# A change to a kernel

A Trainium2 kernel in raw Bass. Each change is traced through the code before it is run; then its result is given, and at the end why.

## The inputs

The reference program's inputs, by name, type and shape:

~~~text
L0_attn_x: float32 [1, 2048, 256]
L0_attn_w_aq: float32 [4, 4, 256, 128]
L0_attn_w_ak: float32 [4, 256, 128]
L0_attn_w_av: float32 [4, 256, 128]
L0_attn_w_ao: float32 [4, 4, 128, 256]
L0_ffn_w_cls: float32 [64, 256]
L0_ffn_bias: float32 [64]
L0_ffn_w_gate_up: float32 [32, 256, 256]
L0_ffn_w_down: float32 [32, 128, 256]
~~~

## The kernel

This version passes the check below. Parts that the changes do not touch are left out, as marked.

~~~python
from contextlib import ExitStack
import numpy as np
import concourse.bass as bass
from concourse import mybir
F32 = mybir.dt.float32
F32R = mybir.dt.float32r
F16 = mybir.dt.float16
BF16 = mybir.dt.bfloat16
I16 = mybir.dt.int16
U32 = mybir.dt.uint32
ALU = mybir.AluOpType
ACT = mybir.ActivationFunctionType
AX = mybir.AxisListType.X
P = 128
T, M = 2048, 256
NT = T // P
MC = M // P
E, Z, K, CAP = 32, 32, 8, 128
EZ = E + Z
FF = 128
G, H, D = 4, 4, 128
SLOT_SUB = 8
SLOT_HI = CAP // SLOT_SUB
# ... lines 24 to 32 stand in the diff
NOT_CHOSEN = 1000.0
class Steps:
    def __init__(self, eng, sem):
        self.eng, self.sem, self.n = eng, sem, 0
    def __call__(self, ins):
        ins.then_inc(self.sem, 1)
# ... lines 39 to 44 stand in the diff
    c = {}
    c["ident"] = ident = sb("ident", [P, P], F32)
    c["ident16"] = ident16 = sb("ident16", [P, P], BF16)
    c["before"] = before = sb("before", [P, P], BF16)
    c["ones16"] = ones16 = sb("ones16", [P, P], BF16)
# ... lines 50 to 58 left out
    c["zeros"] = zeros = sb("zeros", [P, ROW], F32)
    made = ctx.enter_context(nc.semaphore("const_made"))
    with nc.Block() as block:
        @block.sync
        def _(sp):
            for q in range(4):
                ts = slice(q * NT // 4, (q + 1) * NT // 4)
                sp.dma_start(x[:, ts, :], x_in.rearrange("(t p) m -> p t m", p=P)[:, ts, :]).then_inc(x_loaded[q], 16)
        @block.gpsimd
        def _(pool):
# ... lines 69 to 107 left out
def layernorm(dve, v, x, x_loaded, stats, mv, small, var_ready, root_done, xn, xn_ready):
    for t in range(NT):
        if x_loaded is not None and t % (NT // 4) == 0:
            dve.wait_ge(x_loaded[t // (NT // 4)], 16)
        v(dve.bn_stats(stats[:, t, :], x[:, t, :]))
    v.done()
    for t in range(NT):
        v(dve.bn_aggr(mv[:, t, :], stats[:, t, :]))
    v.done()
    var, root, inv, tmp = (small[:, i, :] for i in range(4))
    dve.tensor_scalar(var, mv[:, :, 1], EPS_LN, None, ALU.add).then_inc(var_ready, 1)
    dve.wait_ge(root_done, 1)
    v(dve.reciprocal(inv, root))
    v.done()
    v(dve.tensor_tensor(tmp, inv, inv, ALU.mult))
    v.done()
    v(dve.tensor_tensor(tmp, tmp, var, ALU.mult))
    v.done()
    v(dve.tensor_scalar(tmp, tmp, -0.5, 1.5, ALU.mult, ALU.add))
    v.done()
    v(dve.tensor_tensor(inv, inv, tmp, ALU.mult))
    v.done()
    for t in range(NT):
        ins = dve.tensor_scalar(xn[:, t, :], x[:, t, :], mv[:, t, 0:1], inv[:, t:t + 1],
# ... lines 132 to 143 stand in the diff
    token_acc = [acc_dram[a][0:T, :].rearrange("(t p) m -> p t m", p=P) for a in range(SUMS)]
    with top:
        xt_bank = [top.enter_context(nc.psum_tensor(f"{n}_xt{i}", [P, 512], F32)) for i in range(2)]
        lg = top.enter_context(nc.psum_tensor(f"{n}_lg", [P, NT, EZ], F32))
        slot_bank = [top.enter_context(nc.psum_tensor(f"{n}_slot{i}", [P, 512], F32)) for i in range(2)]
        gu_bank = [top.enter_context(nc.psum_tensor(f"{n}_gu{i}", [P, 512], F32)) for i in range(2)]
        y_bank = [lg[:, i * HALF:i * HALF + M // EZ, :].rearrange("p t e -> p (t e)") for i in range(2)]
        rank = slot_bank[0][:, :].rearrange("p (t e) -> p t e", t=NT)
        tok_index = sb("tok_index", [P, E], U32)
        wgu = sb("wgu", [P, E, MC, 2 * FF], F32)
        wd = sb("wd", [P, E, M], F32)
        rows = sb("rows", [P, ROWS_IN, ROW], F32)
# ... lines 156 to 158 left out
        ys = sb("ys", [P, ROWS_OUT, M], F32)
        lo16 = sb("lo16", [P, E, NT], I16)
        hi16 = sb("hi16", [P, E, NT], I16)
        hot_hi = sb("hot_hi", [P, 2, EG, SLOT_HI, NT], F16)
        hot_lo = sb("hot_lo", [P, EG, SLOT_SUB, NT], F16)
        vals = sb("vals", [P, 2, EG, SLOT_SUB, NT], F16)
        picked = sb("picked", [P, SLOT_SUB, EG], F32)
# ... lines 166 to 171 stand in the diff
        bias = sb("bias", [P, EZ], F32, early)
        stats = sb("stats", [P, NT, 6], F32, early)
        mv = sb("mv", [P, NT, 2], F32, early)
        small = sb("small", [P, 9, NT], F32, early)
        xn = sb("xn", [P, NT, M], F32, early)
        xn_t = sb("xn_t", [P, MC, T], F32, early)
        score = sb("score", [P, NT, EZ], F32, early)
        biased = sb("biased", [P, NT, EZ], F32, early)
# ... lines 180 to 208 stand in the diff
            sp.dma_start(wcls_raw[:, :], w["cls"]).then_inc(w_loaded, 16)
            sp.dma_start(bias[:, :], w["bias"].rearrange("(a n) -> a n", a=1).to_broadcast([P, EZ])).then_inc(w_loaded, 16)
            sp.dma_start(row_dram[T:T + P, :], c["zeros"][:, :]).then_inc(spare_zeroed, 16)
            def fetch(i):
                es = slice(i * FETCH, (i + 1) * FETCH)
                sp.dma_start(wgu[:, es].rearrange("p e c f -> p (e c) f"),
                             w["gate_up"][es].rearrange("e (c p) f -> p (e c) f", p=P)).then_inc(fetched[i], 16)
                sp.dma_start(wd[:, es], w["down"][es].rearrange("e p m -> p e m")).then_inc(fetched[i], 16)
            fetch(0)
# ... lines 218 to 235 stand in the diff
        def _(pool):
            def gather(e):
                if e >= ROWS_IN:
                    pool.wait_ge(y_done, e - ROWS_IN + 1)
                if e % EG == 0:
                    pool.wait_ge(slots_ready, e // EG + 1)
                pool.indirect_dma_start(
# ... lines 243 to 257 stand in the diff
            for e in range(E):
                scatter(e)
                if e + ROWS_IN < E:
# ... lines 261 to 308 stand in the diff
                    act.wait_ge(act_ready, e - 1)
                nc.scalar.activation(gate[:, e % 2, :], gu_bank[e % 2][:, 0:CAP], ACT.Silu).then_inc(silu_done, 1)
# ... lines 311 to 317 stand in the diff
                if e < E:
                    silu(e)
                if e > 0:
                    weigh(e - 1)
        @block.tensor
        def _(pe):
            pe.wait_ge(w_loaded, 32)
            for ch in range(MC):
                ins = pe.transpose(lg[:, ch, :], wcls_raw[:, ch * P:(ch + 1) * P], c["ident"][0:EZ, 0:EZ])
            ins.then_inc(cls_banked, 1)
            def logits(q):
                pe.wait_ge(xt_copied, q + 1)
                for t in range(2 * q, 2 * q + 2):
                    for ch in range(MC):
                        ins = pe.matmul(lg[:, t, :], xn_t[:, ch, t * P:(t + 1) * P], wcls_t[:, ch, :],
                                        start=ch == 0, stop=ch == MC - 1)
# ... lines 334 to 341 stand in the diff
                    for ch in range(MC):
                        ins = pe.transpose(xt_bank[q % 2][:, (t * MC + ch) * P:(t * MC + ch + 1) * P],
                                           xn[:, 2 * q + t, ch * P:(ch + 1) * P], c["ident"][:, :])
                ins.then_inc(xt_banked, 1)
                if q == 1:
# ... lines 347 to 350 left out
            for h in range(2):
                ts = slice(h * HALF, (h + 1) * HALF)
                pe.wait_ge(mask_ready, h + 1)
                pe.matmul(rank[:, ts, :], c["before"][:, :], mask16[:, ts, 0:E], start=h == 0, stop=False,
                          skip_group_check=True)
                ins = pe.matmul(rank[:, ts, :], c["away16"][:, :], mask16[:, ts, 0:E], start=False, stop=False,
                                skip_group_check=True)
                for t in range(h * HALF, min((h + 1) * HALF, NT - 1)):
                    ins = pe.matmul(rank[:, t + 1:, :], c["ones16"][:, :],
                                    mask16[:, t:t + 1, 0:E].to_broadcast([P, NT - 1 - t, E]),
                                    start=False, stop=t == NT - 2, skip_group_check=True)
            ins.then_inc(rank_ready, 1)
            def pick(g):
                pe.wait_ge(group_ready, g + 1)
                if g == 1:
                    pe.wait_ge(pos_read, 1)
                if g >= 2:
                    pe.wait_ge(slots_ready, g - 1)
                for t in range(NT):
                    ins = pe.matmul(slot_bank[(g + 1) % 2][:, 0:EG * SLOT_SUB],
# ... lines 371 to 373 left out
                ins.then_inc(picked_ready, 1)
# ... lines 375 to 378 left out
            def turn(e):
                pe.wait_ge(gathered[e % ROWS_IN], 16 * (e // ROWS_IN + 1))
                if e >= 2:
                    pe.wait_ge(rt_copied, e - 1)
                for ch in range(MC):
                    ins = pe.transpose(xt_bank[e % 2][:, ch * P:(ch + 1) * P], rows[:, e % ROWS_IN, ch * P:(ch + 1) * P],
                                       c["ident"][:, :])
                ins.then_inc(rt_banked, 1)
            def gate_up(e):
                if e % FETCH == 0:
                    pe.wait_ge(fetched[e // FETCH], 32)
# ... lines 390 to 392 left out
                for half in range(2):
                    for ch in range(MC):
                        ins = pe.matmul(gu_bank[e % 2][:, half * CAP:(half + 1) * CAP],
                                        wgu[:, e, ch, half * FF:(half + 1) * FF], rows_t[:, e % 2, ch, :],
                                        start=ch == 0, stop=ch == MC - 1)
                ins.then_inc(gu_banked, 1)
# ... lines 399 to 408 left out
            for e in range(E + 1):
                if e < E:
                    gate_up(e)
                if e + 1 < E:
# ... lines 413 to 415 left out
                for g in range(2, NG):
                    if e == PICK_AT[g]:
                        pick(g)
                    if e == PLACE_AT[g]:
                        place(g)
# ... lines 421 to 454 stand in the diff
            def choose(h):
                hs = slice(h * HALF, (h + 1) * HALF)
                dve.wait_ge(logits_ready, h + 1)
                v(dve.tensor_reduce(big[:, hs], lg[:, hs, :], AX, ALU.max))
                v.done()
                dve.tensor_tensor(biased[:, hs, :], lg[:, hs, :], over(big[:, hs], EZ), ALU.subtract).then_inc(shifted, 1)
                dve.wait_ge(exp_done, h + 1)
                v(dve.tensor_reduce(den[:, hs], score[:, hs, :], AX, ALU.add))
# ... lines 463 to 470 stand in the diff
                for t in range(h * HALF, (h + 1) * HALF):
                    v(dve.max(top8[:, t, :], biased[:, t, :]))
                v.done()
                for t in range(h * HALF, (h + 1) * HALF):
# ... lines 475 to 504 stand in the diff
            v(dve.tensor_scalar(lo16[:, :, :], pos16[:, :, :], SLOT_SUB - 1, None, ALU.bitwise_and))
            v.done()
            v(dve.tensor_tensor(hi16[:, :, :], pos16[:, :, :], lo16[:, :, :], ALU.subtract))
            v.done()
            def mark_hi(g):
                es = slice(g * EG, (g + 1) * EG)
                if g >= 2:
                    dve.wait_ge(picked_ready, g - 1)
                v(dve.tensor_tensor(hot_hi[:, g % 2],
                                    hi16[:, es, :].unsqueeze(2).to_broadcast([P, EG, SLOT_HI, NT]),
                                    c["iota_hi"][:, :, :].unsqueeze(1).to_broadcast([P, EG, SLOT_HI, NT]), ALU.is_equal))
            def mark_lo(g):
                es = slice(g * EG, (g + 1) * EG)
# ... lines 518 to 521 left out
                dve.tensor_tensor(vals[:, g % 2], hot_lo[:, :, :, :],
                                  c["token"][:, :].unsqueeze(1).unsqueeze(1).to_broadcast([P, EG, SLOT_SUB, NT]),
                                  ALU.mult).then_inc(group_ready, 1)
                dve.wait_ge(group_ready, g + 1)
            def spread_out(g):
                dve.wait_ge(picked_ready, g + 1)
                v(dve.tensor_tensor(picked[:, :, :], slot_bank[(g + 1) % 2][:, 0:EG * SLOT_SUB].rearrange("p (e b) -> p b e", e=EG),
                                    c["own"][:, :].unsqueeze(1).to_broadcast([P, SLOT_SUB, EG]), ALU.mult))
                v.done()
                v(dve.tensor_reduce(summed[:, :], picked[:, :, :], AX, ALU.add))
                v.done()
                dve.tensor_tensor(spread[:, :, :], summed[:, :].unsqueeze(1).to_broadcast([P, SLOT_HI, SLOT_SUB]),
                                  c["same_hi"][:, :].unsqueeze(2).to_broadcast([P, SLOT_HI, SLOT_SUB]),
                                  ALU.mult).then_inc(spread_ready, 1)
            def index(g):
                dve.wait_ge(slots_banked, g + 1)
                got = slot_bank[(g + 1) % 2][:, 256:256 + EG]
                v(dve.tensor_scalar(filler[:, :], got, 0.0, c["spare"][:, :], ALU.is_equal, ALU.mult))
                v.done()
                dve.scalar_tensor_tensor(tok_index[:, g * EG:(g + 1) * EG], got, -1.0, filler[:, :],
# ... lines 542 to 550 stand in the diff
            def copy_rows(e):
                dve.wait_ge(rt_banked, e + 1)
                if e >= 2:
                    dve.wait_ge(gu_banked, e - 1)
                dve.tensor_copy(rows_t[:, e % 2], xt_bank[e % 2][:, 0:M].rearrange("p (c s) -> p c s", c=MC)).then_inc(rt_copied, 1)
            def gated(e):
                dve.wait_ge(silu_done, e + 1)
                if e >= 2:
                    dve.wait_ge(y_banked, e - 1)
                dve.tensor_tensor(act_t[:, e % 2, :], gate[:, e % 2, :], gu_bank[e % 2][:, CAP:2 * CAP],
                                  ALU.mult).then_inc(act_ready, 1)
            copy_rows(0)
            for e in range(E):
# ... lines 564 to 569 stand in the diff
                    if e == PICK_AT[g] - 1:
                        mark_lo(g)
                    if e == PLACE_AT[g] - 1:
# ... lines 573 to 587 stand in the diff
CHUNKS = NB * BLOCKS * (BLOCKS + 1) // 2
ITEMS = CHUNKS
ADDS = 2 * BLOCKS
SLOTS = 3
FLUSH = 1
LAG = 2
ROWS = NB * BLOCKS
def cut(sizes, first=0):
    return [range(first + sum(sizes[:q]), first + sum(sizes[:q + 1])) for q in range(len(sizes))]
BESIDE = (1, 1, 2, 4)
BESIDE_EDGE = (2, 1, 1, 1, 2, 1, 1, 1, 2, 1, 1, 2)
GROUPS = [cut((1, 1, 1, 1)), cut((2, 2, 2, 2)), cut((3, 3, 3, 3)), cut((3, 3, 2, 0), sum(BESIDE))]
STATS = 8
def chunk_no(a, ch):
    return sum(r // NB + 1 for r in range(a)) + ch
def item_no(i, j):
    return NB * i * (i + 1) // 2 + j
def head_plan():
    plan = []
    waiting = {"E": [], "N": [], "V": []}
    def flush_exp(n):
        for _ in range(min(n, len(waiting["E"]))):
            plan.append(waiting["E"].pop(0))
    def scores(a, nxt=0):
# ... lines 612 to 618 left out
        waiting["E"] += [("E", (a, ch), nxt) for ch in range(a // NB + 1)]
        waiting["N"].append(("N", (a,), nxt))
    def value(n):
        for _ in range(n):
# ... lines 623 to 627 left out
    def items(i, js):
        for m, j in enumerate(js):
# ... lines 630 to 633 left out
            if waiting["E"]:
# ... lines 635 to 653 left out
    saved = {k: list(v) for k, v in waiting.items()}
    def tail(kind):
        plan.clear()
        for k in waiting:
            waiting[k] = list(saved[k])
# ... lines 659 to 673 left out
        before = None
        at = 0
# ... lines 676 to 713 left out
        return list(plan)
    return body, {kind: tail(kind) for kind in ("next", "edge", "last")}
def opening_plan():
# ... lines 717 to 725 left out
    plan += [("U", (ch,), 0) for ch in range(BLOCKS)]
    plan += [("XV", (ch,), 0) for ch in range(BLOCKS)]
    plan += [("S", (q, 0), 0) for q in range(NB)]
    plan += [("E", (q, 0), 0) for q in range(NB)]
    plan += [("N", (q,), 0) for q in range(NB)]
# ... lines 731 to 737 stand in the diff
    def sem(name):
        return top.enter_context(nc.semaphore(f"at_{name}"))
    body, tails = head_plan()
    uses = {kind: bank_uses(body + tail) for kind, tail in tails.items()}
    last = [("T", (BLOCKS - 1, ROWS - 1)), ("R", (BLOCKS - 1, 0)), ("R", (BLOCKS - 1, 1))]
    assert all(len(u) % SLOTS == 0 and u[-SLOTS:] == last for u in uses.values())
    with top:
        s_bank = [top.enter_context(nc.psum_tensor(f"at_s{i}", [P, BW], F32)) for i in range(BLOCKS)]
        t_bank = [top.enter_context(nc.psum_tensor(f"at_t{i}", [P, BW], F32)) for i in range(SLOTS)]
        o_bank = top.enter_context(nc.psum_tensor("at_o", [P, BW], F32))
# ... lines 748 to 751 left out
        cos = sb("cos", [P, T], F32)
        sin = sb("sin", [P, T], F32)
# ... lines 754 to 761 left out
        wo_raw = sb("wo_raw", [P, M], F32)
        wo = sb("wo", [P, 2, M], F32R)
# ... lines 764 to 767 left out
        early = ExitStack()
        xn = sb("xn", [P, NT, M], F32, early)
        stats = sb("stats", [P, NT, 6], F32, early)
        mv = sb("mv", [P, NT, 2], F32, early)
        small = sb("small", [P, 4, NT], F32, early)
        early.close()
        prob = [sb("prob0", [P, NB, (BLOCKS - 1) * BW], F32), sb("prob1", [P, NB, BLOCKS * BW], F32)]
        step_v, var_ready, root_done, xn_ready, xt_banked, xt_hi, xt_lo = map(
            sem, ("step_v", "var_ready", "root_done", "xn_ready", "xt_banked", "xt_hi", "xt_lo"))
        tables_loaded, wq_loaded, wkv_loaded, wo_loaded = map(sem, ("tables_loaded", "wq_loaded", "wkv_loaded", "wo_loaded"))
        wq_split, wkv_split, wo_split, split_hi = map(sem, ("wq_split", "wkv_split", "wo_split", "split_hi"))
        x_banked, x_swapped, x_cos, x_sin, x_turned, x_hi, x_lo = map(
            sem, ("x_banked", "x_swapped", "x_cos", "x_sin", "x_turned", "x_hi", "x_lo"))
        u_banked, u_copied, v_banked, v_hi, v_lo = map(sem, ("u_banked", "u_copied", "v_banked", "v_hi", "v_lo"))
        s_banked, max_part, max_ready, exp_done, sum_part, inv_ready = map(
            sem, ("s_banked", "max_part", "max_ready", "exp_done", "sum_part", "inv_ready"))
        t_banked, t_hi, t_lo, pv_done, o_hi, o_lo, r_banked = map(
            sem, ("t_banked", "t_hi", "t_lo", "pv_done", "o_hi", "o_lo", "r_banked"))
        r_added = sem("r_added")
        XG = BLOCKS * (1 + H)
        def walk(eng, steps):
# ... lines 789 to 793 left out
            with eng.Fori(0, H - 1) as h:
# ... lines 795 to 801 left out
        def wait_bank(eng, kind, step, hh):
            n = uses[kind].index(step) - SLOTS
            before, back = (uses[kind][n], 0) if n >= 0 else (last[n], 1)
            if before[0] == "T":
                eng.wait_ge(t_lo, (hh - back) * ITEMS + item_no(*before[1]) + 2)
            else:
                eng.wait_ge(r_added, (hh - back) * ADDS + 2 * before[1][0] + before[1][1] + 3)
# ... lines 809 to 814 left out
        block = top.enter_context(nc.Block())
        @block.sync
        def _(sp):
            sp.dma_start(cos[:, :], cos_dram).then_inc(tables_loaded, 16)
            sp.dma_start(sin[:, :], sin_dram).then_inc(tables_loaded, 16)
            def load_kv(which, g):
                sp.dma_start(wkv_raw[:, :, :], w[which][g].rearrange("(c p) d -> p c d", p=P)).then_inc(wkv_loaded, 16)
            def load_q(hh):
                sp.dma_start(wq_raw[:, :, :], w["q"].rearrange("g h (c p) d -> (g h) p c d", p=P)[hh]).then_inc(wq_loaded, 16)
            def load_o(hh):
                sp.dma_start(wo_raw[:, :], w["o"].rearrange("g h d m -> (g h) d m")[hh]).then_inc(wo_loaded, 16)
# ... lines 826 to 831 stand in the diff
                sp.wait_ge(wq_split, hh + 1)
                load_q(hh + 1)
                sp.wait_ge(wo_split, hh + 1)
                load_o(hh + 1)
            with sp.Fori(0, G - 1) as g:
                with sp.Fori(0, H) as h:
                    load_next(g * H + h)
                sp.wait_ge(wkv_split, 2 * g + 2)
                load_kv("k", g + 1)
                sp.wait_ge(wkv_split, 2 * g + 3)
                load_kv("v", g + 1)
            with sp.Fori(0, H - 1) as h:
                load_next((G - 1) * H + h)
        @block.gpsimd
        def _(pool):
            pool.wait_ge(tables_loaded, 32)
            def steps(plan, kind, hh, g, h):
                for what, which, nxt in plan:
                    if what == "X":
                        n = chunk_at(kind, which[0], which[1], g, h, nxt)
                        r = which[1] % 2
                        cs = slice(which[1] * BW, (which[1] + 1) * BW)
                        pool.wait_ge(x_swapped, 2 * (n + 1))
                        pool.tensor_tensor(swapped[:, r, :], swapped[:, r, :], sin[:, cs], ALU.mult).then_inc(x_sin, 1)
                        pool.wait_ge(x_sin, n + 1)
                        pool.wait_ge(x_cos, n + 1)
                        pool.tensor_tensor(turned[:, r, :], turned[:, r, :], swapped[:, r, :], ALU.add).then_inc(x_turned, 1)
            walk(pool, steps)
        @block.scalar
        def _(act):
            act.wait_ge(var_ready, 1)
            nc.scalar.activation(small[:, 1, :], small[:, 0, :], ACT.Sqrt).then_inc(root_done, 1)
            for q in range(NT // 2):
                act.wait_ge(xt_banked, q + 1)
# ... lines 866 to 913 left out
        def _(pe):
            for q in range(NT // 2):
# ... lines 916 to 918 left out
                for t in range(2):
                    for ch in range(MC):
                        ins = pe.transpose(s_bank[q % BLOCKS][:, (t * MC + ch) * P:(t * MC + ch + 1) * P],
                                           xn[:, 2 * q + t, ch * P:(ch + 1) * P], c["ident"][:, :])
                ins.then_inc(xt_banked, 1)
            pe.wait_ge(xt_lo, NT // 2)
            PAIRS = ((0, 0), (0, 1), (1, 0))
            def steps(plan, kind, hh, g, h):
                for what, which, nxt in plan:
                    if what == "X":
# ... lines 929 to 941 left out
                        for m, (wi, xi) in enumerate(PAIRS):
                            for mc in range(MC):
                                ins = pe.matmul(s_bank[ch][:, :], ws[:, wi, mc, :], xt[:, xi, mc, ch * BW:(ch + 1) * BW],
                                                start=m == 0 and mc == 0, stop=m == 2 and mc == MC - 1)
                        ins.then_inc(x_banked, 1)
                    elif what == "U":
# ... lines 948 to 952 left out
                        for m, (wi, xi) in enumerate(PAIRS):
                            for mc in range(MC):
                                ins = pe.matmul(s_bank[ch][:, :], wkv[:, wi, mc, :], xt[:, xi, mc, ch * BW:(ch + 1) * BW],
                                                start=m == 0 and mc == 0, stop=m == 2 and mc == MC - 1)
                        ins.then_inc(u_banked, 1)
                    elif what == "XV":
                        ch, = which
                        pe.wait_ge(u_copied, (g + nxt) * BLOCKS + ch + 1)
                        for t in range(NB):
                            ins = pe.transpose(s_bank[ch][:, t * P:(t + 1) * P], vt[:, (ch * NB + t) * P:(ch * NB + t + 1) * P],
                                               c["ident"][:, :])
                        ins.then_inc(v_banked, 1)
                    elif what == "S":
# ... lines 966 to 979 left out
                        for m, (qi, ki) in enumerate(PAIRS):
                            ins = pe.matmul(out, qt[:, qi, a * P:(a + 1) * P], kt[:, ki, ch * BW:ch * BW + width],
                                            start=m == 0, stop=m == 2 and ch < i)
                        if ch == i:
                            ins = pe.matmul(score_bank(a, ch)[:, width - P:width], c["ident16"][:, :], c["future"][:, :],
                                            start=False, stop=True)
                        ins.then_inc(s_banked, 1)
                    elif what == "T":
# ... lines 988 to 992 left out
                        for r in range(max(j - NB * i, 0), NB):
                            ins = pe.transpose(bank[:, r * P:(r + 1) * P],
                                               prob[i % 2][:, r, j * P:(j + 1) * P], c["ident"][:, :])
                        ins.then_inc(t_banked, 1)
                    elif what == "V":
# ... lines 998 to 1005 left out
                        for m, (vi, pi) in enumerate(PAIRS):
                            ins = pe.matmul(o_bank[:, c0:], vv[:, vi, j, :], pt[:, slot, pi, c0:],
                                            start=m == 0 and j == 0, stop=m == 2 and j == NB * (i + 1) - 1)
                        ins.then_inc(pv_done, 1)
                    elif what == "R":
# ... lines 1011 to 1017 left out
                        for t in range(2):
                            tt = half * 2 + t
                            for m, (oi, wi) in enumerate(PAIRS):
                                ins = pe.matmul(bank[:, t * M:(t + 1) * M], ot[:, oi, tt * P:(tt + 1) * P],
                                                wo[:, wi, :], start=m == 0, stop=m == 2)
                        ins.then_inc(r_banked, 1)
            walk(pe, steps)
        @block.vector
        def _(dve):
            v = Steps(dve, step_v)
            dve.engine_nop().then_inc(o_lo, 1)
            dve.engine_nop().then_inc(r_banked, 1)
            dve.engine_nop().then_inc(t_lo, 1)
            dve.engine_nop().then_inc(r_added, 2)
            dve.engine_nop().then_inc(x_hi, 2)
            dve.engine_nop().then_inc(x_lo, 2)
            layernorm(dve, v, x, None, stats, mv, small, var_ready, root_done, xn, xn_ready)
            for q in range(NT // 2):
                dve.wait_ge(xt_hi, q + 1)
                cols = slice(q * 2 * P, (q + 1) * 2 * P)
                dve.tensor_tensor(xt[:, 1, :, cols].rearrange("p c (t j) -> p t c j", t=2),
                                  s_bank[q % BLOCKS][:, :].rearrange("p (t c j) -> p t c j", t=2, c=MC),
                                  xt[:, 0, :, cols].bitcast(F32).rearrange("p c (t j) -> p t c j", t=2),
                                  ALU.subtract).then_inc(xt_lo, 1)
            def split(parts, raw, done, count):
                dve.tensor_copy(parts[:, 0], raw).then_inc(split_hi, 1)
                dve.wait_ge(split_hi, count)
                dve.tensor_tensor(parts[:, 1], raw, parts[:, 0].bitcast(F32), ALU.subtract).then_inc(done, 1)
            def steps(plan, kind, hh, g, h):
                for what, which, nxt in plan:
# ... lines 1048 to 1070 left out
                    elif what == "X":
# ... lines 1072 to 1076 left out
                        dve.tensor_tensor(turned[:, r, :], s_bank[which[1]][:, :], cos[:, cs], ALU.mult).then_inc(x_cos, 1)
                    elif what == "Y":
# ... lines 1079 to 1082 left out
                        dve.tensor_tensor(dst[:, 1, cs], turned[:, which[1] % 2, :], dst[:, 0, cs].bitcast(F32),
                                          ALU.subtract).then_inc(x_lo, 1)
                    elif what == "XV":
                        ch, = which
                        dve.wait_ge(v_hi, (g + nxt) * BLOCKS + ch + 1)
                        dve.tensor_tensor(vv[:, 1, ch * NB:(ch + 1) * NB, :], s_bank[ch][:, :].rearrange("p (t d) -> p t d", t=NB),
                                          vv[:, 0, ch * NB:(ch + 1) * NB, :].bitcast(F32), ALU.subtract).then_inc(v_lo, 1)
                    elif what == "S":
# ... lines 1091 to 1096 left out
                        ins = dve.tensor_reduce(out, score_bank(a, ch)[:, 0:width], AX, ALU.max, negate=n == 1)
                        ins.then_inc(max_part if n > 1 else max_ready, 1)
# ... lines 1099 to 1102 left out
                    elif what == "N":
# ... lines 1104 to 1108 left out
                        if n > 1:
                            dve.tensor_reduce(row_sum[:, st, 0:1], row_sum[:, st, 0:n], AX, ALU.add).then_inc(sum_part, 1)
                            dve.wait_ge(sum_part, (hh + nxt) * (ROWS - NB) + a - NB + 1)
                        dve.reciprocal(inv_sum[:, a:a + 1], row_sum[:, st, 0:1]).then_inc(inv_ready, 1)
                    elif what == "T":
# ... lines 1114 to 1117 left out
                        dve.tensor_tensor(pt[:, slot, 1, c0:], t_bank[bank_of(kind, (what, which))][:, c0:],
                                          pt[:, slot, 0, c0:].bitcast(F32), ALU.subtract).then_inc(t_lo, 1)
                    elif what == "O":
                        dve.wait_ge(o_hi, hh * BLOCKS + which[0] + 1)
                        dve.tensor_tensor(ot[:, 1, :], o_bank[:, :], ot[:, 0, :].bitcast(F32), ALU.subtract).then_inc(o_lo, 1)
                    elif what == "R":
# ... lines 1124 to 1129 left out
                        for t in range(2):
                            ins = dve.scalar_tensor_tensor(x[:, tt + t, :], bank[:, t * M:(t + 1) * M], inv_sum[:, tt + t:tt + t + 1],
                                                           x[:, tt + t, :], ALU.mult, ALU.add)
                        ins.then_inc(r_added, 1)
            walk(dve, steps)
def program(nc, x_in, w_aq, w_ak, w_av, w_ao, w_cls, bias, w_gate_up, w_down, cos, sin, out):
    with ExitStack() as ctx:
        x = ctx.enter_context(nc.sbuf_tensor("x", [P, NT, M], F32))
        x_loaded = [ctx.enter_context(nc.semaphore(f"x_loaded{q}")) for q in range(4)]
# ... lines 1139 to 1147 stand in the diff
def rotation_tables():
    half = D // 2
    freqs = np.power(np.float32(10000.0), -np.arange(half, dtype=np.float32) / np.float32(half)).astype(np.float32)
    angles = (np.arange(T, dtype=np.float32)[:, None] * freqs[None, :]).astype(np.float64)
    scale = D ** -0.25
    cos, sin = np.cos(angles).T * scale, np.sin(angles).T * scale
    return (np.ascontiguousarray(np.concatenate([cos, cos]).astype(np.float32)),
            np.ascontiguousarray(np.concatenate([-sin, sin]).astype(np.float32)))
def kernel(**inputs):
# ... lines 1157 to 1162 left out
    cos, sin = rotation_tables()
    laid = {**{name: inputs[name] for name in _INS}, "cos": cos, "sin": sin}
# ... lines 1165 to 1174 left out
~~~

## The check

Each version is built for the chip and then run in the instruction-level simulator with its race detector on. The run must end, and the outputs must be finite and agree with the reference within bounds. A version can fail by a data race, a semaphore race, a deadlock, NaN or inf, wrong values, a read of memory that it has not written, or a refusal by the build. The simulator fills memory that was never written with NaN and refuses most reads of bytes that still belong to an earlier tile. The race detector takes semaphore waits and drains, with what follows from them, as order. Queue order serves between TensorE's matmuls and transposes, except in the row-tile case below; on another engine it does not order a compute instruction's write after an earlier compute instruction's read, whatever the distance. It also counts as data races, when nothing orders them, two engines on one PSUM bank and 32-partition quadrant, reads included; two matmuls from different row tiles of one tiling mode into one bank and quadrant; and two Pool instructions in which different Q7 cores both read or both write the same 16 partitions, the cores being counted from each operand's start partition. A wait on an engine's compute instruction covers its earlier compute instructions. Most reads of SBUF or PSUM bytes last written under another tensor's name are refused, padding included.

## Change 1, to the kernel above

~~~diff
--- before.py
+++ after.py
@@ -24,9 +24,11 @@
 EG = P // SLOT_HI
 NG = E // EG
 HALF = NT // 2
-ROWS_IN, ROWS_OUT = 4, 4
+ROWS_IN, ROWS_OUT = 12, 4
 FETCH = 4
 SUMS = 2
+SUM_OF = [0 if e % 2 == 0 and e < E - 2 else 1 for e in range(E)]
+ON_ACT = tuple(range(2, NT, 4))
 ROW = M + E
 ROWS_DRAM = T + P
 EPS_LN, EPS_W, SCALE_W = 1e-5, 1e-20, 1.5
@@ -39,6 +41,17 @@
         self.n += 1
     def done(self):
         self.eng.wait_ge(self.sem, self.n)
+class Signals:
+    def __init__(self, nc, ctx):
+        self.nc, self.ctx, self.of = nc, ctx, {}
+    def __call__(self, name):
+        if name not in self.of:
+            self.of[name] = self.ctx.enter_context(self.nc.semaphore(f"ffn_{name}"))
+        return self.of[name]
+    def numbers(self):
+        nums = sorted(s.num for s in self.of.values())
+        assert nums == list(range(nums[0], nums[-1] + 1))
+        return range(nums[0], nums[-1] + 1)
 def constants(nc, ctx, x, x_in, x_loaded):
     def sb(name, shape, dt):
         return ctx.enter_context(nc.sbuf_tensor(name, shape, dt))
@@ -132,12 +145,10 @@
                                 ALU.subtract, ALU.mult)
         if t % (NT // 4) == NT // 4 - 1:
             ins.then_inc(xn_ready, 1)
-def ffn(nc, n, c, x, x_loaded, w, out):
+def ffn(nc, n, c, sem, x, x_loaded, w, out):
     top = ExitStack()
     def sb(name, shape, dt, ctx=top):
         return ctx.enter_context(nc.sbuf_tensor(f"{n}_{name}", shape, dt))
-    def sem(name):
-        return top.enter_context(nc.semaphore(f"{n}_{name}"))
     row_dram = nc.dram_tensor(f"{n}_row_dram", (ROWS_DRAM, ROW), F32, kind="Internal").ap()
     acc_dram = [nc.dram_tensor(f"{n}_acc_dram{a}", (ROWS_DRAM, M), F32, kind="Internal").ap() for a in range(SUMS)]
     token_rows = row_dram[0:T, :].rearrange("(t p) m -> p t m", p=P)
@@ -166,6 +177,7 @@
         summed = sb("summed", [P, SLOT_SUB], F32)
         spread = sb("spread", [P, SLOT_HI, SLOT_SUB], F16)
         filler = sb("filler", [P, EG], F32)
+        factor = sb("factor", [P, NT], F32)
         early = ExitStack()
         wcls_raw = sb("wcls_raw", [EZ, M], F32, early)
         wcls_t = sb("wcls_t", [P, MC, EZ], F32, early)
@@ -180,29 +192,37 @@
         left = sb("left", [P, NT, EZ], F32, early)
         top8 = sb("top8", [P, NT, K], F32, early)
         mask16 = sb("mask16", [P, NT, EZ], BF16, early)
-        weight = sb("weight", [P, NT, E], F32, early)
         pos16 = sb("pos16", [P, E, NT], I16, early)
         early.close()
         acc = sb("acc", [P, SUMS, NT, M], F32)
         w_loaded, step_v, var_ready, root_done, scale_ready = map(
             sem, ("w_loaded", "step_v", "var_ready", "root_done", "scale_ready"))
-        xn_even, xn_odd, xn_stored, xt_banked, xt_copied = map(
-            sem, ("xn_even", "xn_odd", "xn_stored", "xt_banked", "xt_copied"))
+        xn_act, xn_dve, xn_stored, xt_banked, xt_copied = map(
+            sem, ("xn_act", "xn_dve", "xn_stored", "xt_banked", "xt_copied"))
         cls_banked, cls_copied, logits_ready, shifted, exp_done = map(
             sem, ("cls_banked", "cls_copied", "logits_ready", "shifted", "exp_done"))
-        mask_ready, rank_ready, pos_read, weight_ready, weight_stored = map(
-            sem, ("mask_ready", "rank_ready", "pos_read", "weight_ready", "weight_stored"))
+        mask_ready, rank_ready, pos_read, score_ready, score_stored, factor_ready = map(
+            sem, ("mask_ready", "rank_ready", "pos_read", "score_ready", "score_stored", "factor_ready"))
         group_ready, picked_ready, spread_ready, slots_banked, slots_ready = map(
             sem, ("group_ready", "picked_ready", "spread_ready", "slots_banked", "slots_ready"))
         spare_zeroed = sem("spare_zeroed")
         acc_zeroed = sem("acc_zeroed")
         fetched = [sem(f"fetched{i}") for i in range(E // FETCH)]
-        gathered = [sem(f"gathered{i}") for i in range(ROWS_IN)]
-        scattered = [sem(f"scattered{i}") for i in range(SUMS)]
         rt_banked, rt_copied, gu_banked, silu_done, act_ready, y_banked, y_done = map(
             sem, ("rt_banked", "rt_copied", "gu_banked", "silu_done", "act_ready", "y_banked", "y_done"))
-        acc_loaded = [sem(f"acc_loaded{q}") for q in range(4)]
-        x_added, stored = sem("x_added"), sem("stored")
+        acc_loaded = [[sem(f"acc{a}_loaded{q}") for q in range(4)] for a in range(SUMS)]
+        x_added = [sem(f"x_added{a}") for a in range(SUMS)]
+        stored = sem("stored")
+        gathered = [top.enter_context(nc.semaphore(f"{n}_gathered{i}")) for i in range(ROWS_IN)]
+        scattered = [top.enter_context(nc.semaphore(f"{n}_scattered{i}")) for i in range(SUMS)]
+        def landed(e):
+            return 16 * SUM_OF[:e + 1].count(SUM_OF[e])
+        def xn_by_act(tiles):
+            return sum(t < tiles for t in ON_ACT)
+        def wait_xn(eng, tiles):
+            if xn_by_act(tiles):
+                eng.wait_ge(xn_act, xn_by_act(tiles))
+            eng.wait_ge(xn_dve, tiles - xn_by_act(tiles))
         block = top.enter_context(nc.Block())
         @block.sync
         def _(sp):
@@ -218,18 +238,28 @@
             for a in range(SUMS):
                 sp.dma_start(acc_dram[a].rearrange("(p t) m -> p t m", p=P),
                              c["zeros"][:, 0:M].unsqueeze(1).to_broadcast([P, ROWS_DRAM // P, M])).then_inc(acc_zeroed, 16)
-            for i in range(1, E // FETCH):
-                fetch(i)
-            for a in range(SUMS):
-                sp.wait_ge(scattered[a], 16 * (E // SUMS))
             for q in range(4):
                 ts = slice(q * NT // 4, (q + 1) * NT // 4)
-                for a in range(SUMS):
-                    sp.dma_start(acc[:, a, ts, :], token_acc[a][:, ts, :]).then_inc(acc_loaded[q], 16)
+                wait_xn(sp, (q + 1) * NT // 4)
+                sp.dma_start(token_rows[:, ts, 0:M], xn[:, ts, :]).then_inc(xn_stored, 16)
+            fetch(1)
+            for h in range(2):
+                hs = slice(h * HALF, (h + 1) * HALF)
+                sp.wait_ge(score_ready, h + 1)
+                sp.dma_start(token_rows[:, hs, M:ROW], score[:, hs, 0:E]).then_inc(score_stored, 16)
+            for i in range(2, E // FETCH):
+                sp.wait_ge(gu_banked, (i - 2) * FETCH + 1)
+                fetch(i)
+            sp.wait_ge(factor_ready, 1)
+            for a in range(SUMS):
+                sp.wait_ge(scattered[a], 16 * SUM_OF.count(a))
+                for q in range(4):
+                    ts = slice(q * NT // 4, (q + 1) * NT // 4)
+                    sp.dma_start(acc[:, a, ts, :], token_acc[a][:, ts, :]).then_inc(acc_loaded[a][q], 16)
             if out is not None:
                 for q in range(4):
                     ts = slice(q * NT // 4, (q + 1) * NT // 4)
-                    sp.wait_ge(x_added, q + 1)
+                    sp.wait_ge(x_added[SUMS - 1], q + 1)
                     sp.dma_start(out.rearrange("(t p) m -> p t m", p=P)[:, ts, :], x[:, ts, :]).then_inc(stored, 16)
                 sp.wait_ge(stored, 4 * 16)
         @block.gpsimd
@@ -243,15 +273,16 @@
                     out=rows[:, e % ROWS_IN, :], out_offset=None, in_=row_dram,
                     in_offset=bass.IndirectOffsetOnAxis(tok_index[:, e:e + 1], 0)).then_inc(gathered[e % ROWS_IN], 16)
             def scatter(e):
+                a = SUM_OF[e]
                 pool.wait_ge(y_done, e + 1)
-                if e >= SUMS:
-                    pool.wait_ge(scattered[e % SUMS], 16 * (e // SUMS))
+                if a in SUM_OF[:e]:
+                    pool.wait_ge(scattered[a], landed(e) - 16)
                 pool.indirect_dma_start(
-                    out=acc_dram[e % SUMS], out_offset=bass.IndirectOffsetOnAxis(tok_index[:, e:e + 1], 0),
-                    in_=ys[:, e % ROWS_OUT, :], in_offset=None, compute_op=ALU.add).then_inc(scattered[e % SUMS], 16)
+                    out=acc_dram[a], out_offset=bass.IndirectOffsetOnAxis(tok_index[:, e:e + 1], 0),
+                    in_=ys[:, e % ROWS_OUT, :], in_offset=None, compute_op=ALU.add).then_inc(scattered[a], 16)
             pool.wait_ge(spare_zeroed, 16)
             pool.wait_ge(xn_stored, 64)
-            pool.wait_ge(weight_stored, 16)
+            pool.wait_ge(score_stored, 32)
             for e in range(ROWS_IN):
                 gather(e)
             pool.wait_ge(acc_zeroed, 16 * SUMS)
@@ -261,48 +292,31 @@
                     gather(e + ROWS_IN)
         @block.scalar
         def _(act):
-            def normalize(h):
-                hs = slice(h * HALF, (h + 1) * HALF)
-                act.wait_ge(var_ready, h + 1)
-                nc.scalar.activation(small[:, 1, hs], small[:, 0, hs], ACT.Sqrt).then_inc(root_done, 1)
-                act.wait_ge(scale_ready, h + 1)
-                for t in range(h * HALF, (h + 1) * HALF, 2):
-                    nc.scalar.activation(xn[:, t, :], x[:, t, :], ACT.Identity, bias=small[:, 8, t:t + 1],
-                                         scale=small[:, 2, t:t + 1]).then_inc(xn_even, 1)
+            def normalize(t):
+                nc.scalar.activation(xn[:, t, :], x[:, t, :], ACT.Identity, bias=small[:, 8, t:t + 1],
+                                     scale=small[:, 2, t:t + 1]).then_inc(xn_act, 1)
             def evict(q):
                 act.wait_ge(xt_banked, q + 1)
                 nc.scalar.activation(
                     xn_t[:, :, q * 2 * P:(q + 1) * 2 * P].rearrange("p c (t j) -> p t c j", t=2),
                     xt_bank[q % 2][:, :].rearrange("p (t c j) -> p t c j", t=2, c=MC), ACT.Copy).then_inc(xt_copied, 1)
-            def store(q):
-                ts = slice(q * NT // 4, (q + 1) * NT // 4)
-                act.wait_ge(xn_even, 2 * (q + 1))
-                act.wait_ge(xn_odd, 2 * (q + 1))
-                act.dma_start(token_rows[:, ts, 0:M], xn[:, ts, :]).then_inc(xn_stored, 16)
             def exponent(h):
                 hs = slice(h * HALF, (h + 1) * HALF)
                 act.wait_ge(shifted, h + 1)
                 nc.scalar.activation(score[:, hs, :], biased[:, hs, :], ACT.Exp).then_inc(exp_done, 1)
+            act.wait_ge(var_ready, 1)
+            nc.scalar.activation(small[:, 1, :], small[:, 0, :], ACT.Sqrt).then_inc(root_done, 1)
             act.wait_ge(cls_banked, 1)
             nc.scalar.activation(wcls_t[:, :, :], lg[:, 0:MC, :], ACT.Copy).then_inc(cls_copied, 1)
-            normalize(0)
-            evict(0)
-            evict(1)
-            store(0)
-            evict(2)
-            evict(3)
-            store(1)
-            normalize(1)
-            evict(4)
-            evict(5)
-            store(2)
+            act.wait_ge(scale_ready, 1)
+            normalize(ON_ACT[0])
+            normalize(ON_ACT[1])
+            for q in range(NT // 2):
+                evict(q)
+                if q < 2:
+                    normalize(ON_ACT[q + 2])
             exponent(0)
-            evict(6)
-            evict(7)
-            store(3)
             exponent(1)
-            act.wait_ge(weight_ready, 1)
-            act.dma_start(token_rows[:, :, M:ROW], weight[:, :, :]).then_inc(weight_stored, 16)
             def silu(e):
                 act.wait_ge(gu_banked, e + 1)
                 if e >= 2:
@@ -311,7 +325,7 @@
             def weigh(e):
                 act.wait_ge(y_banked, e + 1)
                 if e >= ROWS_OUT:
-                    act.wait_ge(scattered[e % SUMS], 16 * ((e - ROWS_OUT) // SUMS + 1))
+                    act.wait_ge(scattered[SUM_OF[e - ROWS_OUT]], landed(e - ROWS_OUT))
                 nc.scalar.activation(ys[:, e % ROWS_OUT, :], y_bank[e % 2], ACT.Copy,
                                      scale=rows[:, e % ROWS_IN, M + e:M + e + 1]).then_inc(y_done, 1)
             for e in range(E + 1):
@@ -334,8 +348,7 @@
                 if q % (HALF // 2) == HALF // 2 - 1:
                     ins.then_inc(logits_ready, 1)
             for q in range(NT // 2):
-                pe.wait_ge(xn_even, q + 1)
-                pe.wait_ge(xn_odd, q + 1)
+                wait_xn(pe, 2 * q + 2)
                 if q >= 2:
                     pe.wait_ge(xt_copied, q - 1)
                 for t in range(2):
@@ -421,34 +434,34 @@
         @block.vector
         def _(dve):
             v = Steps(dve, step_v)
-            def normalize(h):
-                ts = range(h * HALF, (h + 1) * HALF)
-                hs = slice(h * HALF, (h + 1) * HALF)
+            var, root, inv, tmp = (small[:, i, :] for i in range(4))
+            for q in range(4):
+                ts = range(q * NT // 4, (q + 1) * NT // 4)
+                if x_loaded is not None:
+                    dve.wait_ge(x_loaded[q], 16)
                 for t in ts:
-                    if x_loaded is not None and t % (NT // 4) == 0:
-                        dve.wait_ge(x_loaded[t // (NT // 4)], 16)
                     v(dve.bn_stats(stats[:, t, :], x[:, t, :]))
                 v.done()
                 for t in ts:
                     v(dve.bn_aggr(mv[:, t, :], stats[:, t, :]))
-                v.done()
-                var, root, inv, tmp = (small[:, i, hs] for i in range(4))
-                dve.tensor_scalar(var, mv[:, hs, 1], EPS_LN, None, ALU.add).then_inc(var_ready, 1)
-                dve.wait_ge(root_done, h + 1)
-                v(dve.reciprocal(inv, root))
-                v.done()
-                v(dve.tensor_tensor(tmp, inv, inv, ALU.mult))
-                v.done()
-                v(dve.tensor_tensor(tmp, tmp, var, ALU.mult))
-                v.done()
-                v(dve.tensor_scalar(tmp, tmp, -0.5, 1.5, ALU.mult, ALU.add))
-                v.done()
-                v(dve.tensor_tensor(inv, inv, tmp, ALU.mult))
-                v.done()
-                dve.scalar_tensor_tensor(small[:, 8, hs], mv[:, hs, 0], -1.0, inv, ALU.mult, ALU.mult).then_inc(scale_ready, 1)
-                for t in ts[1::2]:
-                    dve.tensor_scalar(xn[:, t, :], x[:, t, :], mv[:, t, 0:1], small[:, 2, t:t + 1],
-                                      ALU.subtract, ALU.mult).then_inc(xn_odd, 1)
+            v.done()
+            dve.tensor_scalar(var, mv[:, :, 1], EPS_LN, None, ALU.add).then_inc(var_ready, 1)
+            dve.wait_ge(root_done, 1)
+            v(dve.reciprocal(inv, root))
+            v.done()
+            v(dve.tensor_tensor(tmp, inv, inv, ALU.mult))
+            v.done()
+            v(dve.tensor_tensor(tmp, tmp, var, ALU.mult))
+            v.done()
+            v(dve.tensor_scalar(tmp, tmp, -0.5, 1.5, ALU.mult, ALU.add))
+            v.done()
+            v(dve.tensor_tensor(inv, inv, tmp, ALU.mult))
+            v.done()
+            dve.scalar_tensor_tensor(small[:, 8, :], mv[:, :, 0], -1.0, inv, ALU.mult, ALU.mult).then_inc(scale_ready, 1)
+            for t in range(NT):
+                if t not in ON_ACT:
+                    dve.tensor_scalar(xn[:, t, :], x[:, t, :], mv[:, t, 0:1], inv[:, t:t + 1],
+                                      ALU.subtract, ALU.mult).then_inc(xn_dve, 1)
             big, den, chosen, zero_w = (small[:, i, :] for i in range(4, 8))
             def over(a, width):
                 return a.unsqueeze(2).to_broadcast([P, a.shape[1], width])
@@ -463,8 +476,8 @@
                 v.done()
                 v(dve.reciprocal(den[:, hs], den[:, hs]))
                 v.done()
-                v(dve.tensor_tensor(score[:, hs, :], score[:, hs, :], over(den[:, hs], EZ), ALU.mult))
-                v.done()
+                dve.tensor_tensor(score[:, hs, :], score[:, hs, :], over(den[:, hs], EZ), ALU.mult).then_inc(score_ready, 1)
+                dve.wait_ge(score_ready, h + 1)
                 v(dve.tensor_tensor(biased[:, hs, :], score[:, hs, :],
                                     bias[:, :].unsqueeze(1).to_broadcast([P, HALF, EZ]), ALU.add))
                 v.done()
@@ -475,30 +488,28 @@
                     v(dve.match_replace(left[:, t, :], top8[:, t, :], biased[:, t, :], -3e38))
                 v.done()
                 dve.tensor_tensor(mask16[:, hs, :], biased[:, hs, :], left[:, hs, :], ALU.not_equal).then_inc(mask_ready, 1)
-            normalize(0)
-            normalize(1)
             dve.wait_ge(w_loaded, 32)
             choose(0)
             choose(1)
-            dve.wait_ge(mask_ready, 2)
-            v(dve.tensor_tensor(score[:, :, :], score[:, :, :], mask16[:, :, :], ALU.mult))
-            v.done()
-            v(dve.tensor_reduce(chosen, score[:, :, :], AX, ALU.add))
-            v(dve.tensor_reduce(zero_w, score[:, :, E:EZ], AX, ALU.add))
-            v.done()
-            v(dve.tensor_scalar(chosen, chosen, EPS_W, None, ALU.add))
-            v.done()
-            v(dve.reciprocal(chosen, chosen))
-            v.done()
-            v(dve.tensor_scalar(chosen, chosen, SCALE_W, None, ALU.mult))
-            v.done()
-            v(dve.tensor_tensor(zero_w, zero_w, chosen, ALU.mult))
-            v.done()
-            v(dve.scalar_tensor_tensor(zero_w, zero_w, 1.0, chosen, ALU.add, ALU.mult))
-            v.done()
-            v(dve.tensor_scalar(zero_w, zero_w, 0.5, None, ALU.mult))
-            v.done()
-            dve.tensor_tensor(weight[:, :, :], score[:, :, 0:E], over(zero_w, E), ALU.mult).then_inc(weight_ready, 1)
+            def weight_factor():
+                dve.wait_ge(mask_ready, 2)
+                dve.wait_ge(score_stored, 32)
+                v(dve.tensor_tensor(score[:, :, :], score[:, :, :], mask16[:, :, :], ALU.mult))
+                v.done()
+                v(dve.tensor_reduce(chosen, score[:, :, :], AX, ALU.add))
+                v(dve.tensor_reduce(zero_w, score[:, :, E:EZ], AX, ALU.add))
+                v.done()
+                v(dve.tensor_scalar(chosen, chosen, EPS_W, None, ALU.add))
+                v.done()
+                v(dve.reciprocal(chosen, chosen))
+                v.done()
+                v(dve.tensor_scalar(chosen, chosen, SCALE_W, None, ALU.mult))
+                v.done()
+                v(dve.tensor_tensor(zero_w, zero_w, chosen, ALU.mult))
+                v.done()
+                v(dve.scalar_tensor_tensor(zero_w, zero_w, 1.0, chosen, ALU.add, ALU.mult))
+                v.done()
+                dve.tensor_scalar(factor[:, :], zero_w, 0.5, None, ALU.mult).then_inc(factor_ready, 1)
             dve.wait_ge(rank_ready, 1)
             dve.tensor_scalar(pos16[:, :, :], rank.rearrange("p t e -> p e t"), NOT_CHOSEN, None, ALU.add).then_inc(pos_read, 1)
             dve.wait_ge(pos_read, 1)
@@ -542,9 +553,9 @@
                                          ALU.add, ALU.add).then_inc(slots_ready, 1)
             mark_hi(0)
             mark_lo(0)
+            mark_hi(1)
             spread_out(0)
             index(0)
-            mark_hi(1)
             mark_lo(1)
             spread_out(1)
             index(1)
@@ -564,6 +575,8 @@
                 if e + 1 < E:
                     copy_rows(e + 1)
                 gated(e)
+                if e == FACTOR_AT:
+                    weight_factor()
                 for g in range(2, NG):
                     if e == PICK_AT[g] - 2:
                         mark_hi(g)
@@ -573,15 +586,19 @@
                         spread_out(g)
                     if e == PLACE_AT[g]:
                         index(g)
-            for q in range(4):
-                ts = slice(q * NT // 4, (q + 1) * NT // 4)
-                dve.wait_ge(acc_loaded[q], 16 * SUMS)
-                for a in range(SUMS):
-                    v(dve.tensor_tensor(x[:, ts, :], x[:, ts, :], acc[:, a, ts, :], ALU.add))
-                    v.done()
-                dve.engine_nop().then_inc(x_added, 1)
-PICK_AT = {2: 3, 3: 9}
-PLACE_AT = {2: 5, 3: 11}
+            dve.wait_ge(factor_ready, 1)
+            for a in range(SUMS):
+                for q in range(4):
+                    dve.wait_ge(acc_loaded[a][q], 16)
+                    for t in range(q * NT // 4, (q + 1) * NT // 4):
+                        ins = dve.scalar_tensor_tensor(x[:, t, :], acc[:, a, t, :], factor[:, t:t + 1], x[:, t, :],
+                                                       ALU.mult, ALU.add)
+                    ins.then_inc(x_added[a], 1)
+                if a + 1 < SUMS:
+                    dve.wait_ge(x_added[a], 4)
+PICK_AT = {2: 2, 3: 6}
+PLACE_AT = {2: 4, 3: 8}
+FACTOR_AT = 10
 NB = 4
 BW = NB * P
 BLOCKS = T // BW
@@ -731,7 +748,7 @@
     return plan
 def bank_uses(plan):
     return [s[:2] for s in plan if s[0] in ("T", "R")]
-def attention(nc, c, x, w, cos_dram, sin_dram):
+def attention(nc, c, ffn_signals, x, w, cos_dram, sin_dram):
     top = ExitStack()
     def sb(name, shape, dt, ctx=top):
         return ctx.enter_context(nc.sbuf_tensor(f"at_{name}", shape, dt))
@@ -826,6 +843,7 @@
             load_kv("k", 0)
             load_q(0)
             load_o(0)
+            sp.sem_clear(ffn_signals)
             sp.wait_ge(wkv_split, 1)
             load_kv("v", 0)
             def load_next(hh):
@@ -1139,9 +1157,10 @@
         c = constants(nc, ctx, x, x_in[0], x_loaded)
         wf = {"cls": w_cls, "bias": bias, "gate_up": w_gate_up, "down": w_down}
         wa = {"q": w_aq, "k": w_ak, "v": w_av, "o": w_ao}
-        ffn(nc, "ffn1", c, x, x_loaded, wf, None)
-        attention(nc, c, x, wa, cos, sin)
-        ffn(nc, "ffn2", c, x, None, wf, out[0])
+        signals = Signals(nc, ctx)
+        ffn(nc, "ffn1", c, signals, x, x_loaded, wf, None)
+        attention(nc, c, signals.numbers(), x, wa, cos, sin)
+        ffn(nc, "ffn2", c, signals, x, None, wf, out[0])
 _INS = ["L0_attn_x", "L0_attn_w_aq", "L0_attn_w_ak", "L0_attn_w_av", "L0_attn_w_ao",
         "L0_ffn_w_cls", "L0_ffn_bias", "L0_ffn_w_gate_up", "L0_ffn_w_down"]
 _OUTS = [((1, T, M), "float32")]
~~~

### Trace

1. The diff, in its order.
- `ROWS_IN` goes 4 → 12. `SUM_OF` and `ON_ACT` = (2, 6, 10, 14) are new.
- `Signals` holds the ffn semaphores in the outer context, and `ffn` takes it as `sem`.
- `factor` [P,NT] is added at top level; `weight` leaves the early region.
- `xn_act`/`xn_dve`, `score_ready`/`score_stored`, `factor_ready`, `acc_loaded[a][q]` and `x_added[a]` replace older names. `gathered` and `scattered` stay per call.
- SP takes over the xn and score stores, paces `fetch`, and loads acc per sum.
- Pool scatters by `SUM_OF`. ACT normalizes 4 tiles and waits through `landed`.
- PE uses `wait_xn`. DVE does statistics in quarters, defers `weight_factor`, moves `mark_hi(1)` and adds x with `factor`.
- `PICK_AT`, `PLACE_AT` and `FACTOR_AT` = 10 are set. Attention issues `sp.sem_clear(ffn_signals)`.

2. Does the added row space fit? Bytes per partition follow.
- x is 16384. Constants come to about 3.8 KB (`ident` 512, five bf16 squares 1280, `zeros` 1152, small tables about 900); several stand in omitted lines, so this is an estimate.
- Top tensors: tok_index 128, wgu 65536, wd 32768, rows 12·288·4 = 13824, omitted rows_t/gate/act_t about 4096, ys 4096, lo16+hi16 2048, hot_hi 8192, hot_lo 2048, vals 4096, picked to factor 640. Sum 137472.
- Early: wcls_raw to small 2880, xn+xn_t 32768, score/biased/left 12288, top8 512, mask16 2048, pos16 1024. Sum 51520.
- The total is near 209200 against the about 208 KiB that the Trainium skill's SBUF page gives as usable. Roughly 3.7 KB stays free, subject to the omitted lines.

3. Are the xn waits right? ACT tiles complete in order 2, 6, 10, 14, and DVE completes the other twelve in order. `wait_xn(pe, 2)`: no ACT wait, `xn_dve` ≥ 2, tiles 0 and 1. q=1: act 1, dve 3, tiles 0, 1, 3. q=3: act 2, dve 6. q=7: act 4, dve 12. SP's quarters use 4, 8, 12, 16 tiles with the same counts.

4. Can ACT stall? It waits `var_ready`, does Sqrt, copies the class weights, waits `scale_ready`, then normalizes tiles 2 and 6. `evict(0)` needs only tiles 0 and 1; tile 10 follows it and tile 14 follows `evict(1)`. `evict(4)` needs tile 10, already issued. Both exponents follow `evict(7)`, which depends on nothing in `choose`. DVE finishes every xn tile before `choose(0)`, so no cycle forms.

5. DVE statistics: within a quarter `v.done()` separates `bn_stats` from `bn_aggr`, and one more precedes `var`. `inv` is waited before `small[:, 8]`. In ffn2 there is no x_loaded wait, but x comes through the attention block's end, as before.

6. Score. The normalized value carries `score_ready`; DVE waits on it, then reads. SP waits `score_ready` h+1 and stores 0:E, and Pool waits `score_stored` 32 before gathering. `weight_factor` overwrites score only after `dve.wait_ge(score_stored, 32)`. Neither half's store reads what `choose(1)` or `exponent(1)` writes in the other half.

7. Are values preserved? Formerly weight = masked score · zero_w. Now rows carry the unmasked score, but slots hold only chosen tokens, whose mask is 1, and `factor` = 0.5 · zero_w multiplies at the end. The factor is per token and common to its experts, so it distributes over the sum. Filler rows are zero.

8. Scatter counts. `SUM_OF` gives sum 0 the even e up to 28 (15) and sum 1 the odds and 30 (17). e=0 and e=1 have no wait. e=2: landed 32, waits 16. e=30: fifteen odds before it, waits 240. e=31: waits 256. SP waits 240 and 272. `weigh(4)` waits scattered[0] ≥ 16 and `weigh(31)` waits for e=27's count. Each accumulate on one tensor waits for the previous, so no partial DMA increments mix.

9. Twelve rows. `gather(12)` waits y_done 1, after ACT has read slot 0's scale; PE's transposes of it came earlier through y_banked. `turn(12)` waits gathered[0] ≥ 32. The first 12 gathers need slots_ready 2, done before the expert loop. `gather(16)` follows scatter(4) and needs slots_ready 3; `gather(24)` follows scatter(12) and needs 4.

10. Group schedule. Group 2: mark_hi at DVE e=0, mark_lo at 1, pick at PE e=2, spread_out at 3, place and index at 4. Group 3: 4, 5, 6, 7, 8. Does hot_hi or a slot bank get reused early? `mark_hi(2)` waits picked_ready 1 and `mark_hi(3)` waits 2; `pick(2)` waits slots_ready 1 and `pick(3)` waits 2. `spread` is rewritten at e=7 after index(2) waited slots_banked 3. The moved `mark_hi(1)` writes slot 1 while pick(0) reads slot 0, and group_ready 2 comes later and covers it. `place` and `mark_lo` have omitted lines, but their order against index(0) is unchanged.

11. Fetch pacing: fetch(2) waits gu_banked 1 and is needed at e=8; fetch(7) waits 21 and is needed at 28. The weights have E separate slots. SP reaches factor_ready afterwards, and DVE produces it at e=10 without SP's later work.

12. acc covers bytes of the early region. Could its load hit live data? SP waits factor_ready, after the last uses of score, mask16 and small. mask16's PE reads precede rank_ready, which DVE waited. xn stores precede Pool's scatters, waited through scattered. xn_t reads precede logits_ready. All closed before the first load, even with sum 0 loading while experts 30 and 31 run.

13. Final add: `scalar_tensor_tensor` takes a [P,1] fp32 factor with SBUF inputs, legal on DVE. The second sum waits x_added[0] ≥ 4; output quarter q waits x_added[1] ≥ q+1, whose increments sit on the last tile of each quarter.

14. Shared semaphores. About 54 shared, plus attention's roughly 41 and 5 outer ones, stay under the 256 on the core, of which some are reserved. They are requested consecutively with gathered/scattered after, so the assert in `numbers()` should hold. Is anything in flight at the clear? ffn1's DMA semaphores are all waited in full: w_loaded 32, spare_zeroed 16, xn_stored 64, score_stored 32, acc_zeroed 32, fetched 32, each acc_loaded 16. `stored` is unused there.

15. x_added[1] has no waiter in ffn1. Its last DVE increment is ordered with the clear only by the block's end, the same boundary that must order x for attention. The clear is ordered with ffn2's first increments by the end of attention's block. `Steps` restarts at 0 with step_v cleared. How the builder treats the range argument is not shown.

16. Weighing: no printed line leads to a failure. The riskiest new access is the clear, closed by full DMA waits and block ends on both sides; next is the acc load over early tensors, closed by `sp.wait_ge(factor_ready, 1)` with the scattered wait. The remaining risk is SBUF space and the clear's ordering. The forecast is a pass.

Verdict before the run: it passes the check (chance of passing: 84 in 100).

### Result

The version passed the check. It also gave the right result on a Trainium2 chip.

## Why change 1 passed

A near version failed with a semaphore race:

~~~text
SemaphoreRace: Pool (I-10420) drains, which waits for semaphore $149 ffn_gathered8 to reach 64, the software DGE's count for the DMAs it queued on it, but the semaphore is at 32 after being decremented or cleared without a dma_reset: on hardware Pool is still waiting (dma_reset the semaphore before clearing it).
~~~

From that version to this one:

~~~diff
--- before.py
+++ after.py
@@ -209,6 +209,4 @@
         acc_zeroed = sem("acc_zeroed")
         fetched = [sem(f"fetched{i}") for i in range(E // FETCH)]
-        gathered = [sem(f"gathered{i}") for i in range(ROWS_IN)]
-        scattered = [sem(f"scattered{i}") for i in range(SUMS)]
         rt_banked, rt_copied, gu_banked, silu_done, act_ready, y_banked, y_done = map(
             sem, ("rt_banked", "rt_copied", "gu_banked", "silu_done", "act_ready", "y_banked", "y_done"))
@@ -216,4 +214,6 @@
         x_added = [sem(f"x_added{a}") for a in range(SUMS)]
         stored = sem("stored")
+        gathered = [top.enter_context(nc.semaphore(f"{n}_gathered{i}")) for i in range(ROWS_IN)]
+        scattered = [top.enter_context(nc.semaphore(f"{n}_scattered{i}")) for i in range(SUMS)]
         def landed(e):
             return 16 * SUM_OF[:e + 1].count(SUM_OF[e])
~~~

The easiest place to break is the reuse of `ffn_` semaphores across both `ffn` calls, with `sp.sem_clear(ffn_signals)` between them. What keeps it right is `gathered = [top.enter_context(nc.semaphore(f"{n}_gathered{i}")) for i in range(ROWS_IN)]` and its `scattered` twin. The semaphores that Pool's indirect DMAs increment are created per call, outside `Signals`, so `numbers()` leaves them out and the clear never touches them.

The near version created both with `sem(...)`. Slot 8 of 12 serves e = 8 and e = 20, so each call adds 2 · 16 = 32 to `ffn_gathered8`. After the clear, ffn2 brings the semaphore to 32, while the software DGE has queued 64 over both calls. Those are the two numbers in the message, and Pool's drain waits for 64.

The deciding rule comes from the message: a semaphore that the software DGE counts must have a dma_reset before it is cleared. The other DMAs on shared semaphores are issued by `sp`, which is hardware DGE, and compute instructions increment the rest. The message says hardware would still be waiting; the near version was not run on a chip.

The trace in hindsight. The forecast was right. Step 14 came closest: it puts `gathered`/`scattered` after the shared range, but only for the `numbers()` assert. It never says that clearing them would leave Pool's software DGE count at 64 against 32, so the main protection went unexplained. Its count of 54 shared, 41 and 5 holds.

Step 4 is false where it says "`evict(4)` needs tile 10": q = 4 transposes tiles 8 and 9, and tile 10 is first needed by `evict(5)`. The conclusion stands, since `normalize(ON_ACT[2])` is issued after `evict(0)`.

Steps 2 and 10 rested partly on left-out lines, and step 15 left the builder's handling of the range open. The pass settles that the space fits and the clear is accepted.

To carry over. When semaphores are shared across phases and cleared between them, list which engine's DMAs increment each one. Keep those that Pool's software DGE counts out of the cleared range unless a dma_reset comes first, even when every wait on them has been met.
